# Causal attention block followed by a top-4 mixture-of-experts feed-forward layer

A Trainium2 kernel in raw Bass, and a series of changes to it. Each change is traced through the code, then its result is given.

The kernel normalises 1024 rows in eight tiles of 128, projects them to queries, keys and gated values, and runs causal attention with a learned distance bias in a software pipeline over the steps s, each stage trailing by its `LAG_` number. The Tensor engine multiplies into eight PSUM banks, the Vector engine does row reductions and residuals, and the Scalar engine does exponentials, logarithms and copies out of PSUM. Routing then picks four of 32 experts per row, sorts the choices into 64 slot tiles, and runs each tile through gate, up and down products, with operands split into a high and a low half-precision part. A shared expert is added, gathered rows are combined and normalised again, and the result is stored. Counting semaphores order the engines, and `vec` and `act_` order dependent instructions on the Vector and Scalar engines themselves.

## The inputs

The reference program's inputs, by name, type and shape:

~~~text
L0_attn_x: float32 [2, 512, 256]
L0_attn_ln_gamma: float32 [256]
L0_attn_ln_beta: float32 [256]
L0_attn_expand: float32 [1088, 256]
L0_attn_project: float32 [256, 512]
L0_attn_pos_mult: float32 []
L0_ffn_router_w: float32 [32, 256]
L0_ffn_expert_bias: float32 [32]
L0_ffn_gate_w: float32 [32, 128, 256]
L0_ffn_up_w: float32 [32, 128, 256]
L0_ffn_down_w: float32 [32, 256, 128]
L0_ffn_shared_gate_w: float32 [128, 256]
L0_ffn_shared_up_w: float32 [128, 256]
L0_ffn_shared_down_w: float32 [256, 128]
~~~

## The kernel

This version passes the check below. Parts that the changes do not touch are left out, as marked.

~~~python
from contextlib import ExitStack
from itertools import islice
import concourse.bass as bass
from concourse import mybir
F32 = mybir.dt.float32
F16 = mybir.dt.float16
I32 = mybir.dt.int32
U32 = mybir.dt.uint32
ALU = mybir.AluOpType
ACT = mybir.ActivationFunctionType
AX = mybir.AxisListType.X
P = 128
B, S, D = 2, 512, 256
T = B * S // P
TB = S // P
DC = D // P
QK = D // 8
LOC = D
E, I, K = 32, 128, 4
EW = E + 1
SLOTS = 64
NEG = -1.0e30
EPS = 1e-5
ALPHA = 7.0
LN2 = 0.6931471805599453
AHEAD = 8
RING = 3
SQ_UP = 50
LN_EXP_SET = 6
UP = 64.0
WE = 2 * 2 * I + D
C_ID, C_LT, C_ONE, C_IOTA = 0, P, 2 * P, 3 * P
C_REL, C_MASK = 4 * P, 4 * P + S
C_TOK = C_MASK + S
C_PID = C_TOK + T
C_TRI = C_PID + 1
NCONST = C_TRI + 2 * E
X_Q, X_K = 0, QK
X_LIN, X_PRE, X_VAL = 2 * QK, 2 * QK + LOC, 2 * QK + 2 * LOC
NEXP = 2 * QK + 4 * D
def attn_moe_program(nc, x, consts, small, rbias, expand, project, router, experts, out):
    x1_dram = nc.dram_tensor("x1_rows", [B * S, D], F32)
    y_dram = nc.dram_tensor("slot_rows", [SLOTS * P, D], F32)
    with ExitStack() as ctx:
        def sb(name, shape, dt=F32):
            return ctx.enter_context(nc.sbuf_tensor(name, shape, dt))
        def sem(name):
            return ctx.enter_context(nc.semaphore(name))
        bank = [ctx.enter_context(nc.psum_tensor(f"bank{n}", [P, 512], F32)) for n in range(8)]
# ... lines 50 to 62 left out
        x1T = hT
        qT = sb("qT", [QK, B * S])
        kT = sb("kT", [QK, B * S])
        locT = sb("locT", [P, DC, B * S])
        val = sb("val", [P, T, D])
        gl = sb("gl", [P, 2, S])
        gv = sb("gv", [P, 2, D])
        bmat = sb("bmat", [P, S])
        s_sb = gl
        p_sb = sb("p_sb", [P, 2, S])
        pT = sb("pT", [P, S])
        aT = sb("aT", [P, 2, D])
        y1 = gv
        bst = sb("bst", [P, T, 6])
        mv = sb("mv", [P, T, 2])
        rs = sb("rs", [P, T])
        nt = sb("nt", [P, T, 2])
        mxs = sb("mxs", [P, T, 4])
        pb = sb("pb", [P, 8])
        sc16 = sb("sc16", [P, 4 * P], F16)
        lg = sb("lg", [P, T, E])
        ra = sb("ra", [P, T, E])
        re_ = sb("re_", [P, T, E])
        rb = sb("rb", [P, T, E])
        rc = sb("rc", [P, T, E])
        score = sb("score", [P, T, E])
        sel = sb("sel", [P, T, E])
        top = sb("top", [P, T, 8])
        topi = sb("topi", [P, T, 8], U32)
        topf = sb("topf", [P, T, K], F16)
        oh = sb("oh", [P, T, K, E], F16)
        prod = cst[:, C_REL:C_REL + T * K * E].rearrange("p (t k e) -> p t k e", t=T, k=K)
        pk = sb("pk", [P, T, K])
        psum_k = sb("psum_k", [P, T, 2])
# ... lines 97 to 117 left out
        def ring(at, count, width):
            return work[:, at:at + count * width].rearrange("p (a n) -> p a n", a=count)
        gu, sg, hh = ring(0, 2, 2 * I), ring(4 * I, 2, I), ring(6 * I, 2, I)
        hTs = work[:, 8 * I:8 * I + 4 * P].bitcast(F16).rearrange("p (a n) -> p a n", a=4)
        shared = locT[:, :, :].rearrange("p c (t d) -> p (c t) d", d=D)
        yg = w_hi[:, 0:2 * T * K * D].bitcast(F32).rearrange("p (j d) -> p j d", d=D)
# ... lines 124 to 210 left out
        JOBS = 5 + TB
        def released(n):
            b, j = divmod(n, JOBS)
            if j == 0:
                return qk_ready, 2 * b + 2
            if j in (1, 3):
                return gelu_ready, 6 * b + (j + 1) // 2
            return geglu_ready, 6 * b + (j // 2 if j < 5 else j - 2)
        def last_released(bank_no):
            return released(max(n for n in range(2 * JOBS) if 4 + n % 4 == bank_no))
# ... lines 221 to 224 left out
        SLOT_RUN, SHARED_RUN = range(SLOTS), range(SLOTS, SLOTS + T)
        def among(tile, run):
            return not isinstance(tile, int) or tile in run
        def turn(t):
            b, i = divmod(t, TB)
            if b == B - 1:
                i = TB - 1 - i
            return b * TB + i, b, i
        LAG_PT, LAG_AV, LAG_PJ, LAG_FIN, LAG_XT, LAG_LG = 1, 2, 3, 4, 5, 6
        @block.sync
        def _(sp):
            sp.dma_start(x_sb[:, 0:TB, :], x_rows[:, 0:TB, :]).then_inc(ld_x[0], 16)
            sp.dma_start(cst[:, 0:P], consts[:, 0:P]).then_inc(ld_id, 16)
            sp.dma_start(sml[:, :], small).then_inc(ld_s, 16)
            sp.dma_start(ex_w[:, :, 0:X_VAL], expand[:, :, 0:X_VAL]).then_inc(ld_ex, 16)
            sp.dma_start(x_sb[:, TB:T, :], x_rows[:, TB:T, :]).then_inc(ld_x[1], 16)
            sp.dma_start(ex_w[:, :, X_VAL:NEXP], expand[:, :, X_VAL:NEXP]).then_inc(ld_val, 16)
            sp.dma_start(cst[:, P:NCONST], consts[:, P:NCONST]).then_inc(ld_c, 16)
            sp.dma_start(bias_e[:, :], rbias.to_broadcast([P, E])).then_inc(ld_b, 16)
            sp.dma_start(pj_w[:, :, :], project).then_inc(ld_pj, 16)
            sp.dma_start(rt_w[:, :, :], router).then_inc(ld_pj, 16)
            for e in range(RING):
                sp.dma_start(w_in[:, e, :], experts[:, e, :]).then_inc(ld_w[e], 16)
            with sp.Fori(1, EW // RING) as n:
                for j in range(RING):
                    sp.wait_ge(wlo_ready, RING * n + (j - RING + 1))
                    sp.dma_start(w_in[:, j, :], experts[:, bass.ds(RING * n + j, 1), :].rearrange("p o w -> p (o w)")).then_inc(ld_w[j], 16)
            for t in range(T):
                sp.wait_ge(x1_ready, t + 1)
                tile = turn(t)[0]
                sp.dma_start(x1_rows[tile], x1[:, tile, :]).then_inc(x1_stored, 16)
            with sp.Fori(0, SLOTS // 4) as n:
                for j in range(4):
                    sp.wait_ge(y_ready, 4 * n + (j + 1))
                    sp.dma_start(y_rows[bass.ds(n * (4 * P) + j * P, P), :], y_sb[:, j, :]).then_inc(y_stored[j], 16)
            for t in range(T):
                sp.wait_ge(fin_ready, t + 1)
                sp.dma_start(out_rows[:, t, :], fin[:, t % 2, :]).then_inc(out_stored[t % 2], 16)
            for n in range(2):
                sp.wait_ge(out_stored[n], 16 * T // 2)
        @block.gpsimd
        def _(pool):
            pool.wait_ge(consts_ready, 1)
            pool.wait_ge(ex_done, 2 * JOBS)
            pool.tensor_copy(ohr[:, :, :], iota16.unsqueeze(2).to_broadcast([P, P, T * K])).then_inc(counted, 1)
            pool.wait_ge(exp_ready, T)
            pool.tensor_copy(idt[:, :, :], iota16[:, 0:SLOTS].unsqueeze(2).to_broadcast([P, SLOTS, T * K])).then_inc(counted, 1)
            pool.wait_ge(x1_stored, 16 * T)
            pool.wait_ge(token_ready, 1)
            for m in range(SLOTS):
                if m >= AHEAD:
                    pool.wait_ge(xt_done, m - AHEAD + 1)
                pool.indirect_dma_start(
                    xg[:, m % AHEAD, :], None, x1_dram.ap(),
                    bass.IndirectOffsetOnAxis(ap=token[:, m:m + 1], axis=0)).then_inc(gath[m % AHEAD], 16)
            pool.wait_ge(slots_ready, 1)
            for j in range(4):
                pool.wait_ge(y_stored[j], 16 * SLOTS // 4)
            for t in range(T):
                for k in range(K):
                    n = t * K + k
                    pool.indirect_dma_start(
                        yg[:, n, :], None, y_rows,
                        bass.IndirectOffsetOnAxis(ap=slot_i[:, n:n + 1], axis=0)).then_inc(yg_in[t] if t < T - 1 else yg_last[k], 16)
        @block.tensor
        def _(pe):
            def turn_z(b):
                for c in range(DC):
                    for i in range(TB):
                        t = b * TB + i
                        pe.wait_ge(z_ready, t + 1)
                        mm = pe.transpose(bank[2 * b + c][:, i * P:(i + 1) * P],
                                          z_sb[:, t, c * P:(c + 1) * P], ident)
                    mm.then_inc(zt_done, 1)
            def expand_mm(n, rows, parts, lhs, rhs):
                if n >= 4:
                    pe.wait_ge(*released(n - 4))
                for c in range(DC):
                    mm = pe.matmul(bank[4 + n % 4][0:parts, 0:rows], lhs(c), rhs(c),
                                   start=(c == 0), stop=(c == DC - 1))
                mm.then_inc(ex_done, 1)
# ... lines 306 to 322 left out
            def scores(t):
                tile, b, i = turn(t)
                pe.wait_ge(qk_ready, 2 * (b + 1))
                if t >= 2:
                    pe.wait_ge(smax_ready, t - 1)
                pe.matmul(bank[t % 2][:, 0:(i + 1) * P], qT[:, tile * P:(tile + 1) * P],
                          kT[:, b * S:b * S + (i + 1) * P], start=True, stop=True).then_inc(sc_done, 1)
            def turn_probs(t):
                pe.wait_ge(p_ready, t + 1)
                if t >= 1:
                    pe.wait_ge(pt_ready, t)
                for j in range(turn(t)[2] + 1):
                    mm = pe.transpose(bank[2][:, j * P:(j + 1) * P], p_sb[:, t % 2, j * P:(j + 1) * P], ident)
                mm.then_inc(pt_done, 1)
# ... lines 337 to 384 left out
            XT, GU, HT, DN = (2, 7), (3, 4), (5, 6), (0, 1)
# ... lines 386 to 394 left out
            def three(dst, xs, ws):
                n = len(xs)
                for c in range(n):
                    for a_, b_ in ((0, 0), (0, 1), (1, 0)):
                        mm = pe.matmul(dst, xs[c][a_], ws[c][b_], start=(c == 0 and a_ + b_ == 0),
                                       stop=(c == n - 1 and a_ == 1))
                return mm
            def gate_up_mm(m, j, w):
                pe.wait_ge(xt_ready, m + 1)
                xs = [[xT[:, j % 4, (part * DC + c) * P:(part * DC + c + 1) * P] for part in range(2)] for c in range(DC)]
                three(bank[GU[j % 2]][:, 0:2 * I], xs, w[0:DC]).then_inc(gu_done, 1)
            def turn_h(m, j):
                pe.wait_ge(hh_ready, m + 1)
                pe.transpose(bank[HT[j % 2]][:, 0:P], hh[:, j % 2, :], ident).then_inc(ht_done, 1)
            def down_mm(m, j, w):
                if isinstance(m, int) and m in SLOT_RUN[-2:]:
                    pe.wait_ge(y_ready, m - 1)
                if isinstance(m, int) and m in SHARED_RUN[-2:]:
                    pe.wait_ge(shared_ready, m - 1 - SLOTS)
                pe.wait_ge(ht_ready, m + 1)
                three(bank[DN[j % 2]][:, 0:D], [[hTs[:, j % 4, part * P:(part + 1) * P] for part in range(2)]],
                      w[DC:DC + 1]).then_inc(dn_done, 1)
            def rank_mm(half):
                pe.wait_ge(oh_ready, half + 1)
                if half == 0:
                    pe.wait_ge(smax_ready, T - 1)
                for t in range(half * TB, (half + 1) * TB):
                    for k in range(K):
# ... lines 423 to 431 left out
            def starts_mm():
                pe.wait_ge(ntcol_ready, 1)
                pe.wait_ge(smax_ready, T)
                pe.matmul(bank[1][:, 0:2 * E], ntcol[:, :].to_broadcast([E, P]), cst[0:E, C_TRI:C_TRI + 2 * E],
                          start=True, stop=True).then_inc(start_done, 1)
            def tile_experts_mm():
                pe.wait_ge(te_ready, 1)
                pe.matmul(bank[1][0:1, 0:P], te_col[:, :], ident, start=True, stop=True).then_inc(ter_done, 1)
# ... lines 440 to 457 left out
            def parts_at(e):
                return [[w[:, bass.ds(e + c * 2 * I, D)] for w in (w_hi, w_lo)] for c in range(DC + 1)]
            def weights_of(first, m, back, count):
                _, es = nc.values_load_multi_w_load_instructions(
                    te_row[0:1, bass.ds(m - back, back + count)], engines=[mybir.EngineType.PE],
                    min_val=0, max_val=(E - 1) * WE,
                    skip_runtime_bounds_check_because="the experts' numbers were bounded where they were counted")
                return {first - back + i: parts_at(e) for i, e in enumerate(es)}
            def step(m, j, run, weights, arrived):
                if among(m - 2, run):
# ... lines 468 to 480 left out
                ws = weights_of(0, AHEAD * n, 4, AHEAD)
                arrived = [pe.snap(16 * n + 16), pe.snap(16 * n + 32)]
                for j in range(AHEAD):
                    step(AHEAD * n + j, j, SLOT_RUN, ws, arrived)
            ws = weights_of(SLOTS - AHEAD, SLOTS - AHEAD, 4, AHEAD)
            for m in range(SLOTS - AHEAD, SLOTS + 4):
                step(m, m, SLOT_RUN, ws, {(m + 2) // AHEAD: 16 * SLOTS // AHEAD})
            turn_rows(SLOTS, SLOTS, None)
            turn_rows(SLOTS + 1, SLOTS + 1, None)
            ws = {m: parts_at(E * WE) for m in SHARED_RUN}
            for m in range(SLOTS, SLOTS + T + 4):
                step(m, m, SHARED_RUN, ws, {(m + 2) // AHEAD: None})
        @block.vector
        def _(dve):
            steps = [0]
            def link(ins):
                steps[0] += 1
                ins.then_inc(vec, 1)
                dve.wait_ge(vec, steps[0])
            def polish(cols):
                v, r, a, c = mv[:, cols, 1:2], rs[:, cols].unsqueeze(2), nt[:, cols, 0:1], nt[:, cols, 1:2]
                link(dve.scalar_tensor_tensor(out=a, in0=v, scalar=EPS, in1=r, op0=ALU.add, op1=ALU.mult))
                link(dve.scalar_tensor_tensor(out=c, in0=a, scalar=-0.5, in1=r, op0=ALU.mult, op1=ALU.mult))
                link(dve.scalar_tensor_tensor(out=r, in0=c, scalar=1.5, in1=r, op0=ALU.add, op1=ALU.mult))
            def split_lo(e):
                dve.wait_ge(whi_ready, e + 1)
                cols = slice(e * WE, (e + 1) * WE)
                dve.scalar_tensor_tensor(out=w_lo[:, cols], in0=w_in[:, e % RING, :], scalar=UP, in1=w_hi[:, cols],
                                         op0=ALU.mult, op1=ALU.subtract).then_inc(wlo_ready, 1)
            for b in range(B):
                dve.wait_ge(ld_x[b], 16)
                for t in range(b * TB, (b + 1) * TB):
                    ins = dve.bn_stats(bst[:, t, :], x_sb[:, t, :])
                link(ins)
                for t in range(b * TB, (b + 1) * TB):
                    ins = dve.bn_aggr(mv[:, t, :], bst[:, t, :])
                ins.then_inc(var_ready, 1)
                dve.wait_ge(rstd_ready, b + 1)
                dve.wait_ge(var_ready, b + 1)
                polish(slice(b * TB, (b + 1) * TB))
                for t in range(b * TB, (b + 1) * TB):
                    dve.tensor_scalar(z_sb[:, t, :], x_sb[:, t, :], mv[:, t, 0:1], rs[:, t:t + 1],
                                      ALU.subtract, ALU.mult).then_inc(z_ready, 1)
            dve.wait_ge(ld_id, 16)
            dve.wait_ge(ld_c, 16)
            dve.tensor_copy(sc16[:, :], cst[:, 0:4 * P]).then_inc(consts_ready, 1)
            dve.wait_ge(pos_ready, 1)
            link(dve.scalar_tensor_tensor(out=pb[:, 3:4], in0=sml[:, 2 * DC:2 * DC + 1], scalar=0.0,
                                          in1=pb[:, 2:3], op0=ALU.max, op1=ALU.add))
            link(dve.scalar_tensor_tensor(out=bmat[:, :], in0=cst[:, C_REL:C_REL + S], scalar=pb[:, 3:4],
                                          in1=cst[:, C_MASK:C_MASK + S], op0=ALU.mult, op1=ALU.add))
            experts_left = iter(range(EW))
            for b in range(B):
                for _ in range(2):
                    split_lo(next(experts_left))
                for c in range(2):
                    dve.wait_ge(ex_done, b * JOBS + 3 + 2 * c)
                    dve.wait_ge(gelu_ready, 6 * b + c + 1)
                    dve.tensor_tensor(locT[:, c, b * S:(b + 1) * S], bank[4 + (b * JOBS + 2 + 2 * c) % 4][:, :],
                                      gl[:, c, :], ALU.mult).then_inc(geglu_ready, 1)
                    split_lo(next(experts_left))
                for i in range(TB):
                    dve.wait_ge(gelu_ready, 6 * b + 3 + i)
                    dve.tensor_tensor(val[:, b * TB + i, :], bank[4 + (b * JOBS + 5 + i) % 4][:, 0:D],
                                      gv[:, i % 2, :], ALU.mult).then_inc(geglu_ready, 1)
                    split_lo(next(experts_left))
            def row_max(t):
                tile, b, i = turn(t)
                w = (i + 1) * P
                dve.wait_ge(sc_done, t + 1)
                if t >= 2:
                    dve.wait_ge(exp_ready, t - 1)
                link(dve.tensor_tensor_reduce(s_sb[:, t % 2, 0:w], bank[t % 2][:, 0:w], bmat[:, S - w:S], 1.0,
                                              3.0 * NEG, ALU.add, ALU.max, mxs[:, tile, 0:1]))
                dve.tensor_scalar(mxs[:, tile, 1:2], mxs[:, tile, 0:1], -1.0, None, ALU.mult).then_inc(smax_ready, 1)
            def normalize_probs(t):
                tile, b, i = turn(t)
                w = (i + 1) * P
                dve.wait_ge(exp_ready, t + 1)
                link(dve.reciprocal(mxs[:, tile, 3:4], mxs[:, tile, 2:3]))
                dve.tensor_scalar(p_sb[:, t % 2, 0:w], p_sb[:, t % 2, 0:w], mxs[:, tile, 3:4], None,
                                  ALU.mult).then_inc(p_ready, 1)
            def residual(t):
                tile = turn(t)[0]
                dve.wait_ge(pj_done, t + 1)
                if t >= 2:
                    dve.wait_ge(x1_ready, t - 1)
                link(dve.scalar_tensor_tensor(out=y1[:, t % 2, :], in0=x_sb[:, tile, :], scalar=2.0,
                                              in1=bank[5][:, 0:D], op0=ALU.mult, op1=ALU.add))
                link(dve.bn_stats(bst[:, tile, :], y1[:, t % 2, :]))
                dve.bn_aggr(mv[:, tile, :], bst[:, tile, :]).then_inc(y1_ready, 1)
            def finish_x1(t):
                tile = turn(t)[0]
                dve.wait_ge(rstd2_ready, t + 1)
                polish(slice(tile, tile + 1))
                dve.wait_ge(zt_done, B * DC)
                dve.tensor_scalar(x1[:, tile, :], y1[:, t % 2, :], mv[:, tile, 0:1], rs[:, tile:tile + 1],
                                  ALU.subtract, ALU.mult).then_inc(x1_ready, 1)
            def half(h):
                ts = slice(h * TB, (h + 1) * TB)
                return [b[:, ts, :] for b in (lg, ra, re_, rb, rc, score, sel)]
            def logits_out(h):
                l = half(h)[0]
                dve.wait_ge(lg_done, (h + 1) * TB)
                dve.tensor_copy(l, bank[7 if h else 3][:, 0:TB * E].rearrange("p (t e) -> p t e", e=E)).then_inc(r_dve, 1)
            def one_plus(h):
                l, a, e, u, d, q, c = half(h)
                dve.wait_ge(r_act, 3 * h + 1)
                dve.tensor_scalar(u, e, 1.0, None, ALU.add).then_inc(r_dve, 1)
                dve.wait_ge(r_dve, 3 * h + 2)
                link(dve.scalar_tensor_tensor(out=d, in0=u, scalar=-1.0, in1=e, op0=ALU.add, op1=ALU.subtract))
            def softplus(h):
                l, a, e, u, d, q, c = half(h)
                dve.wait_ge(r_act, 3 * h + 2)
                link(dve.scalar_tensor_tensor(out=a, in0=l, scalar=0.0, in1=a, op0=ALU.max, op1=ALU.add))
                link(dve.tensor_tensor(a, a, d, ALU.subtract))
                dve.tensor_scalar(a, a, 2.0 ** -110, None, ALU.max).then_inc(r_dve, 1)
            def root(h):
                l, a, e, u, d, q, c = half(h)
                dve.wait_ge(r_dve, 3 * h + 3)
                dve.wait_ge(r_act, 3 * h + 3)
                link(dve.tensor_tensor(e, a, u, ALU.mult))
                link(dve.scalar_tensor_tensor(out=d, in0=e, scalar=-0.5, in1=u, op0=ALU.mult, op1=ALU.mult))
                link(dve.scalar_tensor_tensor(out=q, in0=d, scalar=1.5, in1=e, op0=ALU.add, op1=ALU.mult))
            def greatest(h):
                l, a, e, u, d, q, c = half(h)
                link(dve.tensor_tensor(c, q, bias_e[:, :].unsqueeze(1).to_broadcast([P, TB, E]), ALU.add))
                for t in range(h * TB, (h + 1) * TB):
                    ins = dve.max(top[:, t, :], sel[:, t, :])
                link(ins)
# ... lines 611 to 620 left out
            def chosen_scores(h):
                ts = slice(h * TB, (h + 1) * TB)
                dve.wait_ge(oh_ready, h + 1)
                link(dve.tensor_tensor(prod[:, ts, :, :], oh[:, ts, :, :],
                                       score[:, ts, :].unsqueeze(2).to_broadcast([P, TB, K, E]), ALU.mult))
                link(dve.tensor_reduce(pk[:, ts, :], prod[:, ts, :, :], AX, ALU.add))
            def shares():
                link(dve.tensor_reduce(psum_k[:, :, 0:1], pk[:, :, :], AX, ALU.add))
                link(dve.tensor_scalar(psum_k[:, :, 0:1], psum_k[:, :, 0:1], 1e-20, None, ALU.add))
                link(dve.reciprocal(psum_k[:, :, 1:2], psum_k[:, :, 0:1]))
                link(dve.tensor_tensor(pk[:, :, :], pk[:, :, :], psum_k[:, :, 1:2].to_broadcast([P, T, K]), ALU.mult))
            def count_tiles():
                dve.wait_ge(pos_done, 1)
                link(dve.tensor_scalar(ntile_i[:, :], bank[0][:, T * E:(T + 1) * E], float(P - 1), None, ALU.add))
                link(dve.tensor_scalar(ntile_j[:, :], ntile_i[:, :], 7, None, ALU.logical_shift_right))
                link(dve.tensor_copy(ntile[:, :], ntile_j[:, :]))
                dve.tensor_tensor_reduce(ntd[:, :], ntile[0:E, :], ident[0:E, 0:E], 1.0, 0.0, ALU.mult, ALU.add,
                                         ntcol[:, :]).then_inc(ntcol_ready, 1)
            def tile_experts():
                dve.wait_ge(start_done, 1)
                dve.tensor_scalar(base[:, :], bank[1][:, 0:E], float(P), None, ALU.mult)
                link(dve.tensor_copy(ends[:, :], bank[1][:, E:2 * E]))
                link(dve.tensor_scalar(ends[:, :], ends[:, :], cst[:, C_PID:C_PID + 1], None, ALU.is_le, ALU.add,
                                       accum_out=te_col[:, :]))
                dve.tensor_scalar(te_col[:, :], te_col[:, :], float(E - 1), None, ALU.min).then_inc(te_ready, 1)
            def find_slots():
                link(dve.tensor_tensor(posb[:, :, :], bank[0][:, 0:T * E].rearrange("p (t e) -> p t e", e=E),
                                       base[:, :].unsqueeze(1).to_broadcast([P, T, E]), ALU.add))
                link(dve.tensor_tensor(prod[:, :, :, :], oh[:, :, :, :],
                                       posb[:, :, :].unsqueeze(2).to_broadcast([P, T, K, E]), ALU.mult))
                link(dve.tensor_reduce(slot_f[:, :].rearrange("p (t k) -> p t k", k=K), prod[:, :, :, :], AX, ALU.add))
                link(dve.tensor_copy(slot_i[:, :], slot_f[:, :]))
                dve.tensor_scalar(slot_t[:, 0, :], slot_i[:, :], 7, None, ALU.logical_shift_right)
                link(dve.tensor_scalar(slot_t[:, 1, :], slot_i[:, :], P - 1, None, ALU.bitwise_and))
                dve.tensor_copy(slot_r[:, :, :], slot_t[:, :, :]).then_inc(slotr_ready, 1)
                dve.wait_ge(slotr_ready, 1)
            def expert_rows():
                dve.wait_ge(ter_done, 1)
                dve.tensor_scalar(te_row[:, :], bank[1][0:1, 0:SLOTS], float(WE), None, ALU.mult).then_inc(te_loaded, 1)
            def list_operands():
                dve.wait_ge(counted, 2)
                dve.tensor_tensor(idt[:, :, :], idt[:, :, :],
                                  slot_r[:, 0, :].unsqueeze(1).to_broadcast([P, SLOTS, T * K]), ALU.is_equal).then_inc(tile1h_ready, 1)
                dve.tensor_tensor(ohr[:, :, :], ohr[:, :, :],
                                  slot_r[:, 1, :].unsqueeze(1).to_broadcast([P, P, T * K]), ALU.is_equal).then_inc(ohr_ready, 1)
            def token_list():
                dve.wait_ge(list_done, 1)
                dve.tensor_copy(token[:, :], bank[0][:, 0:SLOTS]).then_inc(token_ready, 1)
            def low_xT(m, j):
                dve.wait_ge(xth_ready, m + 1)
                dve.tensor_tensor(xT[:, j % 4, D:2 * D], bank[(2, 7)[j % 2]][:, 0:D], xT[:, j % 4, 0:D],
                                  ALU.subtract).then_inc(xt_ready, 1)
            def clip(m, j):
                dve.wait_ge(gu_done, m + 1)
                dve.tensor_scalar(gu[:, j % 2, :], bank[(3, 4)[j % 2]][:, 0:2 * I], ALPHA * UP, -ALPHA * UP,
                                  ALU.min, ALU.max).then_inc(clipped, 1)
            def low_hT(m, j):
                dve.wait_ge(hth_ready, m + 1)
                dve.tensor_tensor(hTs[:, j % 4, P:2 * P], bank[(5, 6)[j % 2]][:, 0:P], hTs[:, j % 4, 0:P],
                                  ALU.subtract).then_inc(ht_ready, 1)
            def gate_times_up(m, j):
                dve.wait_ge(silu_ready, m + 1)
                dve.tensor_tensor(hh[:, j % 2, :], sg[:, j % 2, :], gu[:, j % 2, I:2 * I], ALU.mult).then_inc(hh_ready, 1)
            for s in range(T + LAG_LG):
                if 0 <= s - LAG_FIN < T:
                    finish_x1(s - LAG_FIN)
                if s == TB + LAG_LG:
                    one_plus(0)
                for e in islice(experts_left, int(s >= 2)):
                    split_lo(e)
                if 0 <= s - 1 < T:
                    normalize_probs(s - 1)
                if 0 <= s - LAG_PJ < T:
                    residual(s - LAG_PJ)
                if s < T:
                    row_max(s)
# ... lines 697 to 724 left out
            def shared_rows(m):
                dve.wait_ge(dn_done, m + 1)
                dve.scalar_tensor_tensor(out=shared[:, m - SLOTS, :], in0=bank[m % 2][:, 0:D], scalar=1.0 / (UP * UP),
                                         in1=x1[:, m - SLOTS, :], op0=ALU.mult, op1=ALU.add).then_inc(shared_ready, 1)
            def step(m, j, run):
                if run == SHARED_RUN and among(m - 5, run):
# ... lines 731 to 753 left out
            done = [0]
            def mark(ins):
                ins.then_inc(tail, 1)
                done[0] += 1
                return done[0]
# ... lines 759 to 771 left out
            def polish_part(t, i, before):
# ... lines 773 to 781 left out
                dve.scalar_tensor_tensor(out=a, in0=mv[:, t, 0:1], scalar=-1.0, in1=r,
                                         op0=ALU.mult, op1=ALU.mult).then_inc(norm_ready, 1)
            added = polished = None
            for t in range(T + 1):
# ... lines 786 to 790 left out
                if t < T:
                    dve.wait_ge(tail, added)
                    dve.wait_ge(tail, mark(dve.bn_stats(bst[:, t, :], acc[:, t % 2, :])))
                    dve.bn_aggr(mv[:, t, :], bst[:, t, :]).then_inc(var3_ready, 1)
        @block.scalar
        def _(act):
            steps = [0]
            def link(ins):
                steps[0] += 1
                ins.then_inc(act_, 1)
                act.wait_ge(act_, steps[0])
            def rstd(cols, ready):
                r = rs[:, cols].unsqueeze(2)
                act.activation(r, mv[:, cols, 1:2], ACT.Ln, bias=EPS).then_inc(act_, 1)
                steps[0] += 1
                act.wait_ge(act_, steps[0])
                act.activation(r, r, ACT.Exp, scale=-0.5).then_inc(ready, 1)
            def load_ln_exp():
                act.add_instruction(mybir.InstLoadActFuncSet(
                    act_func_set_id=LN_EXP_SET, name=nc.get_next_instruction_name(), engine=mybir.EngineType.Activation))
            def split_hi(e):
                act.wait_ge(ld_w[e % RING], 16 * (e // RING + 1))
                act.activation(w_hi[:, e * WE:(e + 1) * WE], w_in[:, e % RING, :], ACT.Copy, scale=UP).then_inc(whi_ready, 1)
            def copy_hT(b):
                for c in range(DC):
                    act.wait_ge(zt_done, b * DC + c + 1)
                    act.activation(hT[:, c, b * S:(b + 1) * S], bank[2 * b + c][:, :], ACT.Identity,
                                   bias=sml[:, DC + c:DC + c + 1], scale=sml[:, c:c + 1]).then_inc(h_ready, 1)
            load_ln_exp()
            act.wait_ge(var_ready, 1)
            rstd(slice(0, TB), rstd_ready)
            act.wait_ge(ld_s, 16)
            link(act.activation(pb[:, 0:1], sml[:, 2 * DC:2 * DC + 1], ACT.Abs))
            link(act.activation(pb[:, 1:2], pb[:, 0:1], ACT.Exp, scale=-1.0))
            act.activation(pb[:, 2:3], pb[:, 1:2], ACT.Ln, bias=1.0).then_inc(pos_ready, 1)
            copy_hT(0)
            act.wait_ge(var_ready, 2)
            rstd(slice(TB, T), rstd_ready)
            experts_left = iter(range(EW))
            for b in range(B):
                n = b * JOBS
                cols = slice(b * S, (b + 1) * S)
                act.wait_ge(ex_done, n + 1)
                act.activation(qT[:, cols], bank[4 + n % 4][0:QK, :], ACT.Copy, scale=float(QK) ** -0.5).then_inc(qk_ready, 1)
                act.activation(kT[:, cols], bank[4 + n % 4][QK:2 * QK, :], ACT.Copy).then_inc(qk_ready, 1)
                split_hi(next(experts_left))
                split_hi(next(experts_left))
                for c in range(2):
                    act.wait_ge(ex_done, n + 2 + 2 * c)
                    if b:
                        act.wait_ge(geglu_ready, 6 * (b - 1) + c + 1)
                    act.activation(gl[:, c, :], bank[4 + (n + 1 + 2 * c) % 4][:, :], ACT.Gelu).then_inc(gelu_ready, 1)
                    split_hi(next(experts_left))
                if b == 0:
                    copy_hT(1)
                for i in range(TB):
                    act.wait_ge(ex_done, n + 6 + i)
                    if i >= 2:
                        act.wait_ge(geglu_ready, 6 * b + 3 + i - 2)
                    elif b:
                        act.wait_ge(geglu_ready, 6 * (b - 1) + 3 + TB - 2 + i)
                    act.activation(gv[:, i % 2, :], bank[4 + (n + 5 + i) % 4][:, D:2 * D], ACT.Gelu).then_inc(gelu_ready, 1)
                    split_hi(next(experts_left))
            load_ln_exp()
            def exps(t):
                tile, b, i = turn(t)
                w = (i + 1) * P
                act.wait_ge(smax_ready, t + 1)
                if t >= 2:
                    act.wait_ge(pt_done, t - 1)
                act.activation(p_sb[:, t % 2, 0:w], s_sb[:, t % 2, 0:w], ACT.Exp, bias=mxs[:, tile, 1:2],
                               accum_out=mxs[:, tile, 2:3]).then_inc(exp_ready, 1)
            def copy_pT(t):
                tile, b, i = turn(t)
                w = (i + 1) * P
                act.wait_ge(pt_done, t + 1)
                if t >= 1:
                    act.wait_ge(av_done, t)
                act.activation(pT[:, 0:w], bank[2][:, 0:w], ACT.Copy).then_inc(pt_ready, 1)
            def copy_aT(t):
                act.wait_ge(av_done, t + 1)
                if t >= 2:
                    act.wait_ge(pj_done, t - 1)
                act.activation(aT[:, t % 2, :], bank[4][:, 0:D], ACT.Copy).then_inc(at_ready, 1)
            def rstd2(t):
                act.wait_ge(y1_ready, t + 1)
                tile = turn(t)[0]
                rstd(slice(tile, tile + 1), rstd2_ready)
            def copy_x1T(t):
                tile = turn(t)[0]
                act.wait_ge(x1t_done, t + 1)
                act.wait_ge(ex_done, 2 * JOBS)
                act.activation(x1T[:, :, tile * P:(tile + 1) * P], bank[6][:, 0:D].rearrange("p (c n) -> p c n", c=DC),
                               ACT.Copy).then_inc(x1t_ready, 1)
            def exp_of_logits(h):
                ts = slice(h * TB, (h + 1) * TB)
                act.wait_ge(r_dve, 3 * h + 1)
                link(act.activation(ra[:, ts, :], lg[:, ts, :], ACT.Abs))
                act.activation(re_[:, ts, :], ra[:, ts, :], ACT.Exp, scale=-1.0).then_inc(r_act, 1)
            def ln_of_sum(h):
                ts = slice(h * TB, (h + 1) * TB)
                act.wait_ge(r_dve, 3 * h + 2)
                act.activation(ra[:, ts, :], rb[:, ts, :], ACT.Ln).then_inc(r_act, 1)
            def inverse_root(h):
                ts = slice(h * TB, (h + 1) * TB)
                act.wait_ge(r_dve, 3 * h + 3)
                link(act.activation(rb[:, ts, :], ra[:, ts, :], ACT.Ln, scale=2.0 ** SQ_UP))
                act.activation(rb[:, ts, :], rb[:, ts, :], ACT.Exp, scale=-0.5, bias=0.5 * SQ_UP * LN2).then_inc(r_act, 1)
            for s in range(T + LAG_LG):
                for lag, stage in ((LAG_XT, copy_x1T), (None, split_hi), (LAG_PJ, rstd2), (LAG_AV, copy_aT),
                                   (LAG_PT, copy_pT), (0, exps), (None, split_hi)):
                    if lag is None:
                        for e in islice(experts_left, int(s >= 1)):
                            stage(e)
                    elif 0 <= s - lag < T:
                        stage(s - lag)
                if s == TB + LAG_LG - 1:
                    exp_of_logits(0)
                if s == TB + LAG_LG:
                    ln_of_sum(0)
                if s == TB + LAG_LG + 1:
                    inverse_root(0)
            exp_of_logits(1)
            ln_of_sum(1)
            inverse_root(1)
            act.wait_ge(tile1h_ready, 1)
            for t in range(T):
                part = idt[:, :, t * K:(t + 1) * K]
                act.activation(part, part, ACT.Copy, scale=cst[:, C_TOK + t:C_TOK + t + 1]).then_inc(idt_ready, 1)
            def high_xT(m, j):
                act.wait_ge(xt_done, m + 1)
                act.activation(xT[:, j % 4, 0:D], bank[(2, 7)[j % 2]][:, 0:D], ACT.Copy).then_inc(xth_ready, 1)
            def silu(m, j):
                act.wait_ge(clipped, m + 1)
                act.activation(sg[:, j % 2, :], gu[:, j % 2, 0:I], ACT.Silu, scale=1.0 / UP).then_inc(silu_ready, 1)
            def high_hT(m, j):
                act.wait_ge(ht_done, m + 1)
                act.activation(hTs[:, j % 4, 0:P], bank[(5, 6)[j % 2]][:, 0:P], ACT.Copy).then_inc(hth_ready, 1)
            def copy_y(m, j):
                if not (isinstance(m, int) and m < 4):
                    act.wait_ge(y_stored[j % 4], 16 * (m // 4) if isinstance(m, int) else 4 * m - 4 * (j % 4))
                act.wait_ge(dn_done, m + 1)
                act.activation(y_sb[:, j % 4, :], bank[j % 2][:, 0:D], ACT.Copy, scale=1.0 / (UP * UP)).then_inc(y_ready, 1)
            def step(m, j, run):
                if run == SLOT_RUN and among(m - 5, run):
                    copy_y(m - 5, j + 3)
                if among(m - 1, run):
                    silu(m - 1, j + 3)
                if among(m - 2, run):
                    high_hT(m - 2, j + 2)
                if among(m + 2, run):
                    high_xT(m + 2, j + 2)
# ... lines 943 to 956 left out
            def finish(t):
                act.wait_ge(norm_ready, t + 1)
                if t >= 2:
                    act.wait_ge(out_stored[t % 2], 16 * (t // 2))
                act.activation(fin[:, t % 2, :], acc[:, t % 2, :], ACT.Identity,
                               bias=nt[:, t, 0:1], scale=rs[:, t:t + 1]).then_inc(fin_ready, 1)
            for t in range(T + 1):
                if t >= 1:
                    finish(t - 1)
                if t < T:
                    act.wait_ge(var3_ready, t + 1)
                    rstd(slice(t, t + 1), rstd3_ready)
def _constants(np):
    c = np.zeros((P, NCONST), np.float32)
    p = np.arange(P)[:, None]
    n = np.arange(P)[None, :]
    c[:, C_ID:C_ID + P] = p == n
    c[:, C_LT:C_LT + P] = p < n
    c[:, C_ONE:C_ONE + P] = 1.0
    c[:, C_IOTA:C_IOTA + P] = n
    rel = np.arange(S)[None, :] - (S - P) - p
    c[:, C_REL:C_REL + S] = np.minimum(rel, 0)
    c[:, C_MASK:C_MASK + S] = np.where(rel > 0, NEG, 0.0)
    c[:, C_TOK:C_TOK + T] = np.arange(T)[None, :] * P + p
    c[:, C_PID:C_PID + 1] = p
    e = np.arange(E)[None, :]
    c[:, C_TRI:C_TRI + E] = p < e
    c[:, C_TRI + E:C_TRI + 2 * E] = p <= e
    return c
def kernel(**inputs):
    import numpy as np
    import concourse.bacc as bacc
    from concourse.bass_utils import run_bass_kernel_spmd as run
    a = {k: np.asarray(v) for k, v in inputs.items()}
    def chunked(w, lead):
        return w.T.reshape(lead, P, w.shape[0]).transpose(1, 0, 2)
    ex = a["L0_attn_expand"]
    loc, value = 2 * QK, 2 * QK + LOC
    pre = 2 * QK + 2 * D
    ex = np.concatenate([ex[0:2 * QK], ex[loc:loc + D], ex[pre:pre + D], ex[value:value + D], ex[pre + D:pre + 2 * D]])
    gate = np.concatenate([a["L0_ffn_gate_w"], a["L0_ffn_shared_gate_w"][None]])
    up = np.concatenate([a["L0_ffn_up_w"], a["L0_ffn_shared_up_w"][None]])
    dn = np.concatenate([a["L0_ffn_down_w"], a["L0_ffn_shared_down_w"][None]])
    gu = np.concatenate([gate, up], axis=1)
    gu = gu.transpose(2, 0, 1).reshape(DC, P, EW, 2 * I).transpose(1, 2, 0, 3).reshape(P, EW, 2 * 2 * I)
    small = np.concatenate([a["L0_attn_ln_gamma"].reshape(DC, P).T, a["L0_attn_ln_beta"].reshape(DC, P).T,
                            np.broadcast_to(a["L0_attn_pos_mult"].reshape(1, 1), (P, 1))], axis=1)
    arrays = {
        "x": a["L0_attn_x"],
        "consts": _constants(np),
        "small": small,
        "rbias": a["L0_ffn_expert_bias"].reshape(1, E),
        "expand": chunked(ex, DC),
        "project": chunked(a["L0_attn_project"], 2 * DC),
        "router": chunked(a["L0_ffn_router_w"], DC),
        "experts": np.concatenate([gu, dn.transpose(2, 0, 1)], axis=2),
    }
    arrays = {k: np.ascontiguousarray(v) for k, v in arrays.items()}
    nc = bacc.Bacc("TRN2", target_bir_lowering=False, num_devices=1)
    args = {k: nc.dram_tensor(f"in_{k}", v.shape, mybir.dt.from_np(v.dtype), kind="ExternalInput").ap()
            for k, v in arrays.items()}
    args["out"] = nc.dram_tensor("out_0", (B, S, D), F32, kind="ExternalOutput").ap()
# ... lines 1019 to 1022 left out
~~~

## The check

Each version is built for the chip and then run in the instruction-level simulator with its race detector on. The run must end, and the outputs must be finite and agree with the reference within bounds. A version can fail by a data race (a PSUM bank conflict among them), a semaphore race, a deadlock, NaN or inf, wrong values, a read of memory that it has not written, or a refusal by the build. The simulator fills memory that was never written with NaN and refuses most reads of bytes that still belong to an earlier tile.

## Change 1, to the kernel above

~~~diff
--- before.py
+++ after.py
@@ -19,7 +19,7 @@
 E, I, K = 32, 128, 4
 EW = E + 1
 SLOTS = 64
-NEG = -1.0e30
+FAR = 1.0e30
 EPS = 1e-5
 ALPHA = 7.0
 LN2 = 0.6931471805599453
@@ -77,7 +77,7 @@
         mv = sb("mv", [P, T, 2])
         rs = sb("rs", [P, T])
         nt = sb("nt", [P, T, 2])
-        mxs = sb("mxs", [P, T, 4])
+        mxs = sb("mxs", [P, T, 3])
         pb = sb("pb", [P, 8])
         sc16 = sb("sc16", [P, 4 * P], F16)
         lg = sb("lg", [P, T, E])
@@ -550,15 +550,14 @@
                 dve.wait_ge(sc_done, t + 1)
                 if t >= 2:
                     dve.wait_ge(exp_ready, t - 1)
-                link(dve.tensor_tensor_reduce(s_sb[:, t % 2, 0:w], bank[t % 2][:, 0:w], bmat[:, S - w:S], 1.0,
-                                              3.0 * NEG, ALU.add, ALU.max, mxs[:, tile, 0:1]))
-                dve.tensor_scalar(mxs[:, tile, 1:2], mxs[:, tile, 0:1], -1.0, None, ALU.mult).then_inc(smax_ready, 1)
+                dve.tensor_tensor_reduce(s_sb[:, t % 2, 0:w], bank[t % 2][:, 0:w], bmat[:, S - w:S], 1.0,
+                                         3.0 * FAR, ALU.add, ALU.min, mxs[:, tile, 0:1]).then_inc(smax_ready, 1)
             def normalize_probs(t):
                 tile, b, i = turn(t)
                 w = (i + 1) * P
                 dve.wait_ge(exp_ready, t + 1)
-                link(dve.reciprocal(mxs[:, tile, 3:4], mxs[:, tile, 2:3]))
-                dve.tensor_scalar(p_sb[:, t % 2, 0:w], p_sb[:, t % 2, 0:w], mxs[:, tile, 3:4], None,
+                link(dve.reciprocal(mxs[:, tile, 2:3], mxs[:, tile, 1:2]))
+                dve.tensor_scalar(p_sb[:, t % 2, 0:w], p_sb[:, t % 2, 0:w], mxs[:, tile, 2:3], None,
                                   ALU.mult).then_inc(p_ready, 1)
             def residual(t):
                 tile = turn(t)[0]
@@ -858,8 +857,8 @@
                 act.wait_ge(smax_ready, t + 1)
                 if t >= 2:
                     act.wait_ge(pt_done, t - 1)
-                act.activation(p_sb[:, t % 2, 0:w], s_sb[:, t % 2, 0:w], ACT.Exp, bias=mxs[:, tile, 1:2],
-                               accum_out=mxs[:, tile, 2:3]).then_inc(exp_ready, 1)
+                act.activation(p_sb[:, t % 2, 0:w], s_sb[:, t % 2, 0:w], ACT.Exp, bias=mxs[:, tile, 0:1], scale=-1.0,
+                               accum_out=mxs[:, tile, 1:2]).then_inc(exp_ready, 1)
             def copy_pT(t):
                 tile, b, i = turn(t)
                 w = (i + 1) * P
@@ -897,7 +896,7 @@
                 link(act.activation(rb[:, ts, :], ra[:, ts, :], ACT.Ln, scale=2.0 ** SQ_UP))
                 act.activation(rb[:, ts, :], rb[:, ts, :], ACT.Exp, scale=-0.5, bias=0.5 * SQ_UP * LN2).then_inc(r_act, 1)
             for s in range(T + LAG_LG):
-                for lag, stage in ((LAG_XT, copy_x1T), (None, split_hi), (LAG_PJ, rstd2), (LAG_AV, copy_aT),
+                for lag, stage in ((LAG_XT, copy_x1T), (None, split_hi), (LAG_AV, copy_aT), (LAG_PJ, rstd2),
                                    (LAG_PT, copy_pT), (0, exps), (None, split_hi)):
                     if lag is None:
                         for e in islice(experts_left, int(s >= 1)):
@@ -975,8 +974,8 @@
     c[:, C_ONE:C_ONE + P] = 1.0
     c[:, C_IOTA:C_IOTA + P] = n
     rel = np.arange(S)[None, :] - (S - P) - p
-    c[:, C_REL:C_REL + S] = np.minimum(rel, 0)
-    c[:, C_MASK:C_MASK + S] = np.where(rel > 0, NEG, 0.0)
+    c[:, C_REL:C_REL + S] = np.maximum(-rel, 0)
+    c[:, C_MASK:C_MASK + S] = np.where(rel > 0, FAR, 0.0)
     c[:, C_TOK:C_TOK + T] = np.arange(T)[None, :] * P + p
     c[:, C_PID:C_PID + 1] = p
     e = np.arange(E)[None, :]
~~~

The change turns the attention bias and mask constants positive, makes `row_max` keep a minimum in a three-column `mxs`, gives `exps` `scale=-1.0`, and moves `copy_aT` ahead of `rstd2`. Two things are to be checked: whether the query-key products in `bank[t % 2]` carry the sign that `exps` now assumes, and whether every wait of `copy_aT` can be met before `rstd2` of the same step issues.

`qT` is written with `scale=float(QK) ** -0.5` and `kT` by a plain `ACT.Copy`, so `scores` puts +q·k/√32 in `bank[t % 2]`. `bmat` is `C_REL` times `pb[:, 3:4]`, plus `C_MASK`. `pb[:, 3:4]` is max(m, 0) + ln(1 + exp(-|m|)), which is positive, so `np.maximum(-rel, 0)` and `FAR` make `bmat` a penalty of zero or more. `exps` computes exp(min - s), that is, exp(min - q·k/√32 - penalty). The penalty lowers a weight as it should, but so does a good match. Leaving the penalty aside, keys with scaled products 2 and -2 get weights in the ratio e^-4 where e^4 is due.

`copy_aT(s - 2)` waits for `pj_done` ≥ s - 3. `rstd2(s - 4)`, one step earlier, already stood behind `residual(s - 4)`, which waits for the same count. `copy_aT(s - 2)` also waits for `av_done` ≥ s - 1, which needs `pT` from `copy_pT(s - 2)`, issued in Scalar step s - 1. The `rstd2` of step s serves `finish_x1` in Vector step s + 1. The new order holds nothing up.

Masked weights are still 0 and row sums finite, so the run ends with finite but wrong attention, which residual and routing carry into `out`.

Verdict: it gives wrong values.

Result: the version gave wrong values.

~~~text
output 0 (2, 512, 256): relative error 1.200e+00 (under 2e-2 is asked for); farthest at (1, 487, 142): -2.3437294960021973 for 4.012375831604004
~~~

## Change 2, to the kernel above

This one passes the check and is taken as given; a later change starts from it.

~~~diff
--- before.py
+++ after.py
@@ -897,7 +897,7 @@
                 link(act.activation(rb[:, ts, :], ra[:, ts, :], ACT.Ln, scale=2.0 ** SQ_UP))
                 act.activation(rb[:, ts, :], rb[:, ts, :], ACT.Exp, scale=-0.5, bias=0.5 * SQ_UP * LN2).then_inc(r_act, 1)
             for s in range(T + LAG_LG):
-                for lag, stage in ((LAG_XT, copy_x1T), (None, split_hi), (LAG_PJ, rstd2), (LAG_AV, copy_aT),
+                for lag, stage in ((LAG_XT, copy_x1T), (None, split_hi), (LAG_AV, copy_aT), (LAG_PJ, rstd2),
                                    (LAG_PT, copy_pT), (0, exps), (None, split_hi)):
                     if lag is None:
                         for e in islice(experts_left, int(s >= 1)):
~~~

## Change 3, on top of change 2

~~~diff
--- before.py
+++ after.py
@@ -19,7 +19,7 @@
 E, I, K = 32, 128, 4
 EW = E + 1
 SLOTS = 64
-NEG = -1.0e30
+FAR = 1.0e30
 EPS = 1e-5
 ALPHA = 7.0
 LN2 = 0.6931471805599453
@@ -77,7 +77,7 @@
         mv = sb("mv", [P, T, 2])
         rs = sb("rs", [P, T])
         nt = sb("nt", [P, T, 2])
-        mxs = sb("mxs", [P, T, 4])
+        mxs = sb("mxs", [P, T, 3])
         pb = sb("pb", [P, 8])
         sc16 = sb("sc16", [P, 4 * P], F16)
         lg = sb("lg", [P, T, E])
@@ -550,15 +550,14 @@
                 dve.wait_ge(sc_done, t + 1)
                 if t >= 2:
                     dve.wait_ge(exp_ready, t - 1)
-                link(dve.tensor_tensor_reduce(s_sb[:, t % 2, 0:w], bank[t % 2][:, 0:w], bmat[:, S - w:S], 1.0,
-                                              3.0 * NEG, ALU.add, ALU.max, mxs[:, tile, 0:1]))
-                dve.tensor_scalar(mxs[:, tile, 1:2], mxs[:, tile, 0:1], -1.0, None, ALU.mult).then_inc(smax_ready, 1)
+                dve.tensor_tensor_reduce(s_sb[:, t % 2, 0:w], bank[t % 2][:, 0:w], bmat[:, S - w:S], 1.0,
+                                         3.0 * FAR, ALU.add, ALU.min, mxs[:, tile, 0:1]).then_inc(smax_ready, 1)
             def normalize_probs(t):
                 tile, b, i = turn(t)
                 w = (i + 1) * P
                 dve.wait_ge(exp_ready, t + 1)
-                link(dve.reciprocal(mxs[:, tile, 3:4], mxs[:, tile, 2:3]))
-                dve.tensor_scalar(p_sb[:, t % 2, 0:w], p_sb[:, t % 2, 0:w], mxs[:, tile, 3:4], None,
+                link(dve.reciprocal(mxs[:, tile, 2:3], mxs[:, tile, 1:2]))
+                dve.tensor_scalar(p_sb[:, t % 2, 0:w], p_sb[:, t % 2, 0:w], mxs[:, tile, 2:3], None,
                                   ALU.mult).then_inc(p_ready, 1)
             def residual(t):
                 tile = turn(t)[0]
@@ -831,7 +830,7 @@
                 n = b * JOBS
                 cols = slice(b * S, (b + 1) * S)
                 act.wait_ge(ex_done, n + 1)
-                act.activation(qT[:, cols], bank[4 + n % 4][0:QK, :], ACT.Copy, scale=float(QK) ** -0.5).then_inc(qk_ready, 1)
+                act.activation(qT[:, cols], bank[4 + n % 4][0:QK, :], ACT.Copy, scale=-float(QK) ** -0.5).then_inc(qk_ready, 1)
                 act.activation(kT[:, cols], bank[4 + n % 4][QK:2 * QK, :], ACT.Copy).then_inc(qk_ready, 1)
                 split_hi(next(experts_left))
                 split_hi(next(experts_left))
@@ -858,8 +857,8 @@
                 act.wait_ge(smax_ready, t + 1)
                 if t >= 2:
                     act.wait_ge(pt_done, t - 1)
-                act.activation(p_sb[:, t % 2, 0:w], s_sb[:, t % 2, 0:w], ACT.Exp, bias=mxs[:, tile, 1:2],
-                               accum_out=mxs[:, tile, 2:3]).then_inc(exp_ready, 1)
+                act.activation(p_sb[:, t % 2, 0:w], s_sb[:, t % 2, 0:w], ACT.Exp, bias=mxs[:, tile, 0:1], scale=-1.0,
+                               accum_out=mxs[:, tile, 1:2]).then_inc(exp_ready, 1)
             def copy_pT(t):
                 tile, b, i = turn(t)
                 w = (i + 1) * P
@@ -975,8 +974,8 @@
     c[:, C_ONE:C_ONE + P] = 1.0
     c[:, C_IOTA:C_IOTA + P] = n
     rel = np.arange(S)[None, :] - (S - P) - p
-    c[:, C_REL:C_REL + S] = np.minimum(rel, 0)
-    c[:, C_MASK:C_MASK + S] = np.where(rel > 0, NEG, 0.0)
+    c[:, C_REL:C_REL + S] = np.maximum(-rel, 0)
+    c[:, C_MASK:C_MASK + S] = np.where(rel > 0, FAR, 0.0)
     c[:, C_TOK:C_TOK + T] = np.arange(T)[None, :] * P + p
     c[:, C_PID:C_PID + 1] = p
     e = np.arange(E)[None, :]
~~~

The change negates `qT`, the bias and the mask, replaces the row maximum and its negation by one minimum in a three-column `mxs`, and gives `exps` `scale=-1.0`. Two things are to be checked: whether every term summed into `s_sb` has changed sign exactly once, and whether `smax_ready` on the single `tensor_tensor_reduce` covers all that `exps` and `scores` wait for.

`qT` now carries `scale=-float(QK) ** -0.5` while `kT` stays a plain copy, so `bank[t % 2]` holds -q·k/√32. `C_REL` becomes `np.maximum(-rel, 0)`, the exact negative of `np.minimum(rel, 0)`, and `C_MASK` becomes +1e30 where `rel > 0`. The multiplier `pb[:, 3:4]` is unchanged, so `bmat` is negated once. Every term of `s_sb` has changed sign once. The minimum, started at 3e30, is the negated row maximum, and `exps` forms exp(-s + min): score minus maximum. A masked key gives exp(-1e30) = 0.

The one `tensor_tensor_reduce` reads `bank[t % 2]` and writes both `s_sb[:, t % 2, 0:w]` and `mxs[:, tile, 0:1]`, which are the score and bias operands of `exps`. The Trainium skill's PSUM page states that an increment attached to an engine instruction fires on its completion. `scores(t)` waits for `smax_ready` ≥ t - 1, the increment of `row_max(t - 2)`, the previous reader of that bank. There is still one increment per tile, eight in all, as `starts_mm` needs. The sum goes to column 1, and `reciprocal` takes it to column 2 behind `exp_ready`.

Verdict: it passes the check.

Result: the version passed the check.

## Change 4, to the kernel above

~~~diff
--- before.py
+++ after.py
@@ -858,8 +858,8 @@
                 act.wait_ge(smax_ready, t + 1)
                 if t >= 2:
                     act.wait_ge(pt_done, t - 1)
-                act.activation(p_sb[:, t % 2, 0:w], s_sb[:, t % 2, 0:w], ACT.Exp, bias=mxs[:, tile, 1:2],
-                               accum_out=mxs[:, tile, 2:3]).then_inc(exp_ready, 1)
+                act.activation(p_sb[:, t % 2, 0:w], s_sb[:, t % 2, 0:w], ACT.Exp, bias=mxs[:, tile, 0:1], scale=-1.0,
+                               accum_out=mxs[:, tile, 1:2]).then_inc(exp_ready, 1)
             def copy_pT(t):
                 tile, b, i = turn(t)
                 w = (i + 1) * P
~~~

The change makes `exps` take its bias from column 0 of `mxs`, use `scale=-1.0`, and put its row sum in column 1. Two things are to be checked: whether the column that `normalize_probs` passes to `reciprocal` is the one that `exps` fills, and whether scale and bias applied to `s_sb` give each score minus its row's maximum.

`exps` now puts its row sum in `mxs[:, tile, 1:2]`, while `normalize_probs` still calls `dve.reciprocal(mxs[:, tile, 3:4], mxs[:, tile, 2:3])`. The sum lands in column 1, over the negated maximum, and the reciprocal takes column 2, which `exps` does not fill. This is one fault, but `normalize_probs(t)` stands behind `dve.wait_ge(exp_ready, t + 1)`, so `exps` of the same tile is met first.

`row_max` keeps its signs: `s_sb` holds q·k/√32 plus `bmat`, with `NEG` at masked keys, and column 0 holds the maximum. With `scale=-1.0` and column 0 as bias, `exps` computes exp(max - s), the reverse of score minus maximum, so no unmasked exponent is below 0. At t = 0, `turn` gives tile 0 and w = 128, and row p has 127 - p masked columns, 8128 of 16384 in all. There s is about -1e30, the exponent about +1e30, and exp overflows fp32 to infinity. An unmasked score more than about 89 below its row's maximum overflows too. The first activation of the attention loop, which reads the `gl` storage under the name `s_sb`, already yields infinities, before any reciprocal is taken.

Verdict: it produces NaN or inf.

Result: the version produced NaN or inf.

~~~text
NonfiniteError: dt.float32@gl_set:[[1024, 128], [1, 128]]_acted has 12452 nonfinite elements, 76.0009765625%
~~~

## Change 5, on top of change 3

~~~diff
--- before.py
+++ after.py
@@ -675,7 +675,7 @@
                                   ALU.min, ALU.max).then_inc(clipped, 1)
             def low_hT(m, j):
                 dve.wait_ge(hth_ready, m + 1)
-                dve.tensor_tensor(hTs[:, j % 4, P:2 * P], bank[(5, 6)[j % 2]][:, 0:P], hTs[:, j % 4, 0:P],
+                dve.tensor_tensor(hTs[:, j % 4, P:2 * P], hh[:, j % 2, :], hTs[:, j % 4, 0:P],
                                   ALU.subtract).then_inc(ht_ready, 1)
             def gate_times_up(m, j):
                 dve.wait_ge(silu_ready, m + 1)
~~~

The change makes `low_hT` subtract the half-precision `hTs` from `hh[:, j % 2, :]` in place of the PSUM bank that `turn_h` writes. Two things are to be checked: whether `hh[:, j % 2, :]` holds, element for element, the values that `high_hT` rounded into `hTs`, and whether that slot of `hh` still belongs to tile `m` when `low_hT` reads it.

`gate_times_up` writes `hh[:, j % 2, :]` with tokens on partitions and the 128 hidden channels along the row. `turn_h` transposes that into bank 5 or 6, and `high_hT` copies the bank into `hTs[:, j % 4, 0:P]`, channels on partitions. So element (p, n) of the high part is the rounded h[n, p], while `hh` at (p, n) is h[p, n]. The new difference is h[p, n] minus the rounded h[n, p], which is not a rounding remainder.

`low_hT` waits for `hth_ready`, `high_hT` for `ht_done`, and `turn_h` for `hh_ready`, each with m + 1, so `gate_times_up(m)` has filled the slot by then. Ownership cannot rescue the result: with tile m still in the slot, the elements remain the wrong ones.

`down_mm` calls `three`, which adds high·w_hi, high·w_lo and low·w_hi. High plus low is now h[p, n] up to rounding, so the main product contracts over tokens instead of channels: output row n mixes channel n of 128 different tokens. This happens in all 64 slot tiles and the 8 shared ones, so `out` is finite and wrong.

Verdict: it gives wrong values.

Result: the version gave wrong values.

~~~text
output 0 (2, 512, 256): relative error 1.370e+00 (under 2e-2 is asked for); farthest at (1, 135, 163): -3.1819794178009033 for 4.231388092041016
~~~
